# A change to a kernel

A Trainium2 kernel in raw Bass. Each change is traced through the code before it is run; then its result is given, and at the end why.

## The inputs

From the reference program:

~~~python
kernel_name = 'mk_adaln_d1_jaxref_r4_eba5d7'
~~~

The reference program's inputs, by name, type and shape:

~~~text
L0_attn_x: float32 [2, 4096, 256]
L0_attn_ln1_w: float32 [2, 256]
L0_attn_ln2_w: float32 [2, 256]
L0_attn_x_maa: float32 [2, 256]
L0_attn_w_maa: float32 [2, 256]
L0_attn_k_maa: float32 [2, 256]
L0_attn_v_maa: float32 [2, 256]
L0_attn_r_maa: float32 [2, 256]
L0_attn_g_maa: float32 [2, 256]
L0_attn_tm_w1: float32 [2, 256, 160]
L0_attn_tm_w2: float32 [2, 5, 32, 256]
L0_attn_td_w1: float32 [2, 256, 64]
L0_attn_td_w2: float32 [2, 64, 256]
L0_attn_time_decay: float32 [2, 4, 64]
L0_attn_time_first: float32 [2, 4, 64]
L0_attn_Wr: float32 [2, 256, 256]
L0_attn_Wk: float32 [2, 256, 256]
L0_attn_Wv: float32 [2, 256, 256]
L0_attn_Wo: float32 [2, 256, 256]
L0_attn_Wg: float32 [2, 256, 256]
L0_attn_gn_w: float32 [2, 256]
L0_attn_gn_b: float32 [2, 256]
L0_attn_ck_maa: float32 [2, 256]
L0_attn_cr_maa: float32 [2, 256]
L0_attn_cWk: float32 [2, 256, 768]
L0_attn_cWv: float32 [2, 768, 256]
L0_attn_cWr: float32 [2, 256, 256]
L0_attn_ln_out_w: float32 [256]
L0_ffn_w_gate: float32 [704, 256]
L0_ffn_w_up: float32 [704, 256]
L0_ffn_w_down: float32 [256, 704]
L0_c: float32 [2, 256]
L0_wmod: float32 [256, 1536]
~~~

## The kernel

This version passes the check below. Parts that the changes do not touch are left out, as marked.

~~~python
from contextlib import ExitStack
import concourse.bass as bass
from concourse import mybir
ALU = mybir.AluOpType
ACT = mybir.ActivationFunctionType
F32 = mybir.dt.float32
U8 = mybir.dt.uint8
AX = mybir.AxisListType
P = 128
EPS = 1e-5
BLOCK = 16
GROW = 1.0 + 2.0 ** -23
# ... lines 13 to 15 left out
PE, DVE, AC, POOL = "PE", "DVE", "ACT", "POOL"
# ... lines 17 to 58 left out
    if kind in ("lna", "lnb", "turn"):
        return f"{kind}.{arg.rstrip('01')}"
    if kind in ("mf", "lev", "ck", "st", "ov"):
# ... lines 62 to 67 left out
    for engine, text in ORDER.items():
# ... lines 69 to 84 left out
EVENTS = {
# ... lines 86 to 97 left out
def adaln_rwkv_fp4_kernel(nc, a, out):
    B, T, D = a["L0_attn_x"].shape
    L, _, E5 = a["L0_attn_tm_w1"].shape
    E = E5 // 5
    ED = a["L0_attn_td_w1"].shape[2]
    _, H, HS = a["L0_attn_time_decay"].shape
    FF = a["L0_attn_cWk"].shape[2]
    I = a["L0_ffn_w_gate"].shape[0]
    KC = D // P
    HP = P // HS
    NC = B
    TT = NC * P
    N = T // P
    FT = FF // P
    IT = -(-I // P)
    LAST = I - (IT - 1) * P
    KH = 2
    IH = I // KH
    LEVELS = (P // 2).bit_length() - 1
    HH = P // 2
    NB = D // BLOCK
    IB = I // BLOCK
    W = NC * D
# ... lines 121 to 125 left out
    BASE, TOTAL, PLAN, BEFORE, BANK_TOTAL = {}, {}, {}, {}, [0] * 8
# ... lines 127 to 136 left out
        for kind, arg in stages:
# ... lines 138 to 150 left out
    with ExitStack() as ctx:
# ... lines 152 to 164 left out
        wo = sb("wo", [P, L, KC, D])
# ... lines 166 to 170 left out
        downT = sb("downT", [P, IT, D])
# ... lines 172 to 175 left out
        masks = sb("masks", [P, LEVELS, NC * KC * HH // 2], U8)
# ... lines 177 to 182 left out
        xin = sb("xin", [P, NC, D])
        x2 = sb("x2", [P, NC, D])
        hand = each("hand", [P, NC, D])
        xres = each("xres", [P, NC, D])
        xn = each("xn", [P, NC, D], L + 1)
# ... lines 188 to 190 left out
        rk = each("rk", [P, 2, KC, TT])
        lora = each("lora", [P, 2, TT])
        decay_h = each("decay_h", [P, P])
        dec = each("dec", [P, 2, W])
        gg = each("gg", [P, KC, TT])
        tok = each("tok", [P, 3, W])
        att = each("att", [P, HP, NC * KC, HH])
        S = each("S", [P, 2, KC, NC, HS])
        q_out, q_magic, q_s, q_norm, ffn_h = (sb(n, [P, I]) for n in ("q_out", "q_magic", "q_s", "q_norm", "ffn_h"))
        xqT = sb("xqT", [P, KC, TT])
        hqT = sb("hqT", [P, IT, TT])
# ... lines 202 to 213 left out
        xq = q_out
# ... lines 215 to 224 left out
        ru = [mixin[b][:, 0] for b in range(L)]
        rr = [rk[b][:, 0] for b in range(L)]
        kk = [rk[b][:, 1] for b in range(L)]
        k_in = [mixin[b][:, 3] for b in range(L)]
        r_in = [mixin[b][:, 4] for b in range(L)]
        xagain = tok[0][:, 1, :].rearrange("p (c d) -> p c d", c=NC)
        cm_r = [dec[b][:, 0, :] for b in range(L)]
        cm_t = [dec[b][:, 1, :] for b in range(L)]
        relu = [[mixin[b][:, j] for j in range(3)] for b in range(L)]
        flatmix = [mixin[b][:, :, :, :].rearrange("p f k t -> p (f k t)") for b in range(L)]
        def heads(ap):
# ... lines 236 to 241 stand in the diff
            return tots[b][:, W - (W >> (j - 2)):W - (W >> (j - 1))]
        ps_all = ctx.enter_context(nc.psum_tensor("ps_all", [P, 8, 512], F32))
        ps = [ps_all[:, k, :] for k in range(8)]
        ev = {name: {b: sem(f"{name}{b}") for b in range(L + 1) if (name, b) in TOTAL} for name in EVENTS}
        full = [sem(f"bank_full{k}") for k in range(8)]
        free = [sem(f"bank_free{k}") for k in range(8)]
        x_loaded, x_loaded_again, stored = sem("x_loaded"), sem("x_loaded_again"), sem("stored")
        small_loaded, mod_loaded, raw_loaded, weights_loaded = (sem(n) for n in ("small_loaded", "mod_loaded", "raw_loaded", "weights_loaded"))
        consts, su_pe, su_act, su_dve, su_pool, mod_step, wv_step, passed, pe_passed = (
            sem(n) for n in ("consts", "su_pe", "su_act", "su_dve", "su_pool", "mod_step", "wv_step", "passed", "pe_passed"))
        def col(name, l, k):
            n = (VECS.index(name) * L + l) * KC + k
            return vcol[:, n:n + 1]
        def bank(b, kind, arg, use, n=0):
            return ps[PLAN[b, kind, arg, use][0][n]]
# ... lines 257 to 259 left out
        def after(eng, i, name, b, kind, arg, k=None):
            m = EVENTS[name][1] if k is None else k
            eng.wait_ge(ev[name][b], i * TOTAL[name, b] + BASE[name, b, kind, arg] + m)
        def filled(eng, i, b, kind, arg, use):
            ks, n = PLAN[b, kind, arg, use]
            eng.wait_ge(full[ks[0]], i * BANK_TOTAL[ks[0]] + n + 1)
        def emptied(eng, i, b, kind, arg, use):
            ks, n = PLAN[b, kind, arg, use]
            eng.wait_ge(free[ks[0]], (i + 1) * BANK_TOTAL[ks[0]] + n + 1)
        def fill(pe, i, b, kind, arg, use):
            for turns_ago, k, n in BEFORE[b, kind, arg, use]:
                pe.wait_ge(free[k], (i + 1 - turns_ago) * BANK_TOTAL[k] + n + 1)
        Q_EVENTS = ["q_amax", "q_scale", "q_over", "q_recip", "q_norm", "q_neg", "q_abs", "q_sum", "q_grid", "q_out"]
# ... lines 273 to 275 left out
        def free_of(b, kind, arg, use):
            return free[PLAN[b, kind, arg, use][0][0]]
        raw = flat(tok[0])
        su_norm, su_magic, su_out = flatmix[0][:, 0:IT * D], flatmix[1][:, 0:IT * D], flat(tok[1])
        su_amax, su_scl, su_over, su_rcp, su_neg = (x[:, :] for x in (xres[0][:, 0], xres[0][:, 1], xres[1][:, 0], xres[1][:, 1], hand[0][:, 0]))
        lnout, vrows = sx[0][:, 0, :], sx[1][0:NV + B * KC, 0, 0:P]
        fmasks = att[1][:, :, :, :].rearrange("p e g t -> p (e g) t")[:, 0:LEVELS, 0:P // 2]
        SETS = [IT * D, IT * D, KC * I]
# ... lines 284 to 293 left out
        def per_block(x, nb):
            return x[:, 0:nb].unsqueeze(2).broadcast_to([P, nb, BLOCK])
        def quant_norm(v, src, n, am, sc, ov, rc, ng, norm, wait, sig):
# ... lines 297 to 299 left out
            v.tensor_scalar(sc[:, 0:nb], am[:, 0:nb], 1.0 / 6.0, 1e-12, ALU.mult, ALU.max).then_inc(sig["q_scale"], 1)
            wait(v, "q_scale", 1)
            v.tensor_scalar(ov[:, 0:nb], sc[:, 0:nb], GROW, None, ALU.mult).then_inc(sig["q_over"], 1)
            v.tensor_scalar(ng[:, 0:nb], sc[:, 0:nb], -1.0, None, ALU.mult).then_inc(sig["q_neg"], 1)
# ... lines 304 to 306 left out
            v.tensor_tensor(blocks(norm, n), blocks(src, n), per_block(rc, nb), ALU.mult).then_inc(sig["q_norm"], 1)
# ... lines 308 to 310 left out
        def quant_grid(v, n, ng, norm, magic, dst, wait, sig):
# ... lines 312 to 318 left out
            v.tensor_tensor(blocks(dst, n), blocks(norm, n), per_block(ng, nb), ALU.mult).then_inc(sig["q_out"], 1)
# ... lines 320 to 330 left out
        def turns(eng, places, steps):
            def turn(t, there):
# ... lines 333 to 343 left out
        def _(sp):
# ... lines 345 to 351 left out
            for k in range(KC):
                sp.dma_start(flatmix[k][:, 0:6 * D], a["L0_wmod"][k * P:(k + 1) * P, :]).then_inc(mod_loaded, 16)
            sp.dma_start(xin[:, :, :], x_tiles[:, 0]).then_inc(x_loaded, 16)
            sp.sem_inc(stored, 16)
            sp.wait_ge(su_pool, 1)
            for n, name in enumerate(("L0_ffn_w_gate", "L0_ffn_w_up")):
                if n:
                    sp.wait_ge(suq["q_norm"], n)
                sp.dma_start(raw[:, 0:(IT - 1) * D].rearrange("p (j d) -> p j d", d=D),
                             a[name][0:(IT - 1) * P, :].rearrange("(j p) d -> p j d", p=P)).then_inc(raw_loaded, 16)
                sp.dma_start(raw[0:LAST, (IT - 1) * D:IT * D], a[name][(IT - 1) * P:I, :]).then_inc(raw_loaded, 16)
# ... lines 363 to 380 left out
            last = max(lag for _, kind, _, lag in PLACES[POOL] if kind == "dn") - first
# ... lines 382 to 395 left out
        def _(pool):
            pool.memset(raw[:, (IT - 1) * D:IT * D], 0.0).then_inc(su_pool, 1)
            for l in range(L):
                for name, dst in (("L0_attn_tm_w1", tm_w1), ("L0_attn_td_w1", td_w1), ("L0_attn_Wk", wk), ("L0_attn_Wr", wr),
                                  ("L0_attn_Wv", wv), ("L0_attn_Wg", wg), ("L0_attn_Wo", wo), ("L0_attn_cWk", cwk),
                                  ("L0_attn_cWr", cwr), ("L0_attn_cWv", cwv)):
                    pool.dma_start(dst[:, l, :, :], a[name][l].rearrange("(k p) n -> p k n", p=P)).then_inc(weights_loaded, 16)
# ... lines 403 to 406 left out
            pool.memset(ident[:, :], 0.0).then_inc(su_pool, 1)
            pool.memset(fmasks, 1.0).then_inc(su_pool, 1)
            pool.memset(powc[:, :], -0.5).then_inc(su_pool, 1)
            pool.wait_ge(su_pool, 4)
            pool.affine_select(out=ident[:, :], in_=ident[:, :], compare_op=ALU.not_equal, fill=1.0, base=0,
                               pattern=[[-1, P]], channel_multiplier=1).then_inc(consts, 1)
            for j in range(LEVELS):
                half = 1 << j
                m = fmasks[:, j, :].rearrange("p (n h) -> p n h", h=half)
                pool.affine_select(out=m, in_=m, compare_op=ALU.is_ge, fill=0.0, base=0,
                                   pattern=[[-2 * half, P // 2 // half], [0, half]], channel_multiplier=1).then_inc(su_pool, 1)
            pool.wait_ge(su_pool, 4 + LEVELS)
            for j in range(LEVELS):
                half = 1 << j
                m = fmasks[:, j, :].rearrange("p (n h) -> p n h", h=half)
                pool.affine_select(out=m, in_=m, compare_op=ALU.is_ge, fill=0.0, base=half - 1,
                                   pattern=[[2 * half, P // 2 // half], [0, half]], channel_multiplier=-1).then_inc(su_pool, 1)
            pool.wait_ge(su_pool, 4 + 2 * LEVELS)
            pool.wait_ge(consts, 1)
            for q in range(2):
                p, t = slice(q * HH, (q + 1) * HH), slice(q * HH // 2, (q + 1) * HH // 2)
                for n in range(NC * KC):
                    pool.tensor_copy(masks[p, :, n * HH // 2:(n + 1) * HH // 2], fmasks[p, :, t]).then_inc(su_pool, 1)
                    pool.tensor_copy(dmask[p, n, :], ident[p, q * HH:(q + 1) * HH]).then_inc(su_pool, 1)
            pool.wait_ge(su_pool, 4 + 2 * LEVELS + 4 * NC * KC)
            for l in range(L):
                pool.memset(att[l][:, :, :, :], 0.0).then_inc(su_pool, 1)
                pool.memset(S[l][:, :, :, :, :], 0.0).then_inc(su_pool, 1)
# ... lines 435 to 440 stand in the diff
                pool.tensor_tensor(rstd[b][:, :], var[b][:, :], powc[:, 0:NC], ALU.pow).then_inc(ev["ln_rstd"][b], 1)
            def h0(i, b, _):
                if not (isinstance(i, int) and i == 0):
                    after(pool, i - 1, "cm_done", b, "cv", 0)
                after(pool, i, "h_scaled", b, "h0", 0)
                pool.tensor_tensor(xres[b][:, :, :], xn[b][:, :, :], rows[:, :, 0, :], ALU.add)\
                    .then_inc(ev["h_done"][b], 1)
            def shift(i, b, kind, l, stage):
                h = hT[kind, l]
                emptied(pool, i, b, "turn", f"{kind}{l}", "x")
                pool.tensor_tensor(sx[b][:, :, :].rearrange("p k (c t) -> p (k c) t", t=P), h[:, :, :, 0:P].rearrange("p k c t -> p (k c) t"),
                                   h[:, :, :, 1:P + 1].rearrange("p k c t -> p (k c) t"), ALU.subtract).then_inc(ev["shifted"][b], 1)
            def mix(i, b, l):
                shift(i, b, "tm", l, "mix")
            def cmix(i, b, l):
                shift(i, b, "cm", l, "cmix")
            def mf(i, b, lf):
                l, f = lf
                emptied(pool, i, b, "mf", lf, "m")
                m = mixes(b, f).rearrange("p k (c t) -> p (k c) t", t=P)
                pool.tensor_tensor(m, m, hT["tm", l][:, :, :, 1:P + 1].rearrange("p k c t -> p (k c) t"), ALU.add).then_inc(ev["mixed"][b], 1)
            def tot(i, b, l):
                after(pool, i, "decay", b, "pw2", l)
                for j in range(1, LEVELS + 1):
                    if j > 1:
                        after(pool, i, "tots", b, "tot", l, j - 1)
                    t = decays(b, j).rearrange("p (n two) -> p n two", two=2)
# ... lines 468 to 479 stand in the diff
            def gnb(i, b, l):
                after(pool, i, "gn_var", b, "gna", l)
                pool.tensor_tensor(grstd[b][:, :], gvar[b][:, :], powc[:, :], ALU.pow).then_inc(ev["gn_rstd"][b], 1)
            def yt(i, b, l):
                emptied(pool, i, b, "pg", l, "g")
# ... lines 485 to 496 stand in the diff
                pool.wait_ge(stored, i * 16 + 16)
                after(pool, i, "x2_scaled", b, "x2", 0)
                pool.tensor_tensor(x2[:, :, :], xagain, xn[b][:, :, :], ALU.add).then_inc(ev["x2_done"][b], 1)
            def hf(i, b, _):
                after(pool, i, "h_scaled", b, "hf", 0)
                pool.tensor_tensor(xn[b][:, :, :], xn[b][:, :, :], rows[:, :, 3, :], ALU.add)\
                    .then_inc(ev["h_done"][b], 1)
            def dn(i, b, _):
                emptied(pool, i, b, "dn", 0, "o")
                pool.tensor_tensor(x2[:, :, :], x2[:, :, :], xn[b][:, :, :], ALU.add).then_inc(ev["y_done"][b], 1)
            steps = {"lna": lna, "h0": h0, "mix": mix, "cmix": cmix, "mf": mf, "tot": tot, "st": st, "gnb": gnb, "yt": yt,
                     "cv": cv, "x2": x2_, "hf": hf, "dn": dn}
            turns(pool, PLACES[POOL], steps)
        @block.scalar
        def _(act):
            act.wait_ge(su_dve, VCOL)
            act.activation(csig[:, :], vcol[:, NV:NV + B * KC], ACT.Sigmoid).then_inc(su_act, 1)
            for g in range(3):
                quant_abs(act, SETS[g], su_norm, su_magic, suq_wait(g), suq)
                act.wait_ge(su_pe, 3 + g)
                if g < 2:
                    for k in range(KC):
                        dst = (gateT, upT)[g]
                        act.activation(dst[:, k, 0:512], ps[2 * k][:, :], ACT.Copy)
                        act.activation(dst[:, k, 512:I], ps[2 * k + 1][:, 0:I - 512], ACT.Copy).then_inc(su_act, 1)
                else:
                    for t in range(IT // 2):
                        for j in range(2):
                            n = P if 2 * t + j < IT - 1 else LAST
                            act.activation(downT[0:n, 2 * t + j, :], ps[t][0:n, j * D:(j + 1) * D], ACT.Copy).then_inc(su_act, 1)
            def turn(i, b, s):
                kind, l = s[:2], int(s[2])
                h = hT[kind, l]
                filled(act, i, b, "turn", s, "x")
                act.activation(h[:, :, :, 0], h[:, :, :, P], ACT.Copy).then_inc(ev["carried"][b], 1)
                after(act, i, "carried", b, "turn", s)
                for k in range(KC):
                    ins = act.activation(h[:, k, :, 1:P + 1], bank(b, "turn", s, "x")[:, k * TT:(k + 1) * TT].rearrange("p (c t) -> p c t", t=P), ACT.Copy,
                                         scale=col("ln1_w" if kind == "tm" else "ln2_w", l, k))
                ins.then_inc(free_of(b, "turn", s, "x"), 1)
            def mix(i, b, l):
                filled(act, i, b, "mix", l, "m")
                m = bank(b, "mix", l, "m")
                act.activation(lora[b][:, 0, :], m[:, 0:TT], ACT.Tanh)
                act.activation(lora[b][P - E:P, 1, :], m[P - E:P, TT:2 * TT], ACT.Tanh).then_inc(free_of(b, "mix", l, "m"), 1)
            def pw1(i, b, l):
                filled(act, i, b, "pw1", l, "d")
                act.activation(decay_h[b][:, :], bank(b, "pw1", l, "d")[:, 0:P], ACT.Tanh).then_inc(free_of(b, "pw1", l, "d"), 1)
            def move(kind, use, dst, func):
                def step(i, b, arg):
                    filled(act, i, b, kind, arg, use)
                    act.activation(dst(b, arg), bank(b, kind, arg, use)[:, :], func).then_inc(free_of(b, kind, arg, use), 1)
                return step
            def pk(i, b, l):
                filled(act, i, b, "pk", l, "k")
                act.activation(flat(kk[b]), bank(b, "pk", l, "k")[:, :], ACT.Copy).then_inc(free_of(b, "pk", l, "k"), 1)
            def pr(i, b, l):
                filled(act, i, b, "pr", l, "r")
                act.activation(flat(rr[b]), bank(b, "pr", l, "r")[:, :], ACT.Sigmoid).then_inc(free_of(b, "pr", l, "r"), 1)
# ... lines 556 to 558 left out
                ins.then_inc(ev["ru"][b], 1)
            def pg(i, b, l):
                filled(act, i, b, "pg", l, "g")
                act.activation(sig[b], bank(b, "pg", l, "g")[:, :], ACT.Sigmoid).then_inc(ev["gate_sig"][b], 1)
            def pw2(i, b, l):
# ... lines 564 to 567 left out
                ins.then_inc(free_of(b, "pw2", l, "w"), 1)
                emptied(act, i, b, "pw2", l, "w")
                act.activation(wdec[b], flat(e1[b]), ACT.Exp, scale=-1.0).then_inc(ev["decay"][b], 1)
            def ck(i, b, lj):
                r = flat(relu[b][lj[1]])
                filled(act, i, b, "ck", lj, "k")
                act.activation(r, bank(b, "ck", lj, "k")[:, :], ACT.Relu).then_inc(free_of(b, "ck", lj, "k"), 1)
                emptied(act, i, b, "ck", lj, "k")
                act.activation(r, r, ACT.Square).then_inc(ev["relu2"][b], 1)
            def gna(i, b, l):
                filled(act, i, b, "ov", (l, 0), "o")
                act.activation(o_sq[b].rearrange("p (e n) -> p e n", e=HP), banks(b, "ov", (l, 0), "o")[:, :, 0:W // HP], ACT.Square)\
                    .then_inc(ev["gn_sq"][b], 1)
            def yt(i, b, l):
# ... lines 582 to 585 left out
                ins.then_inc(free_of(b, "yt", l, "y"), 1)
            def qa(i, b, arg):
                quant_abs(act, W if arg == "x" else I, q_norm, q_magic, q_wait(i, arg), q_sig)
            def gu(i, b, cu):
                filled(act, i, b, "gu", cu, "g")
                act.activation(q_s[:, cu[1] * IH:(cu[1] + 1) * IH], bank(b, "gu", cu, "g")[:, 0:IH], ACT.Sigmoid)\
                    .then_inc(ev["ffn_sig"][b], 1)
            def ht(i, b, c):
                t = slice(c * P, (c + 1) * P)
                filled(act, i, b, "ht", c, "a")
                act.activation(hqT[:, 0:4, t], bank(b, "ht", c, "a")[:, :].rearrange("p (j t) -> p j t", t=P), ACT.Copy)\
                    .then_inc(free_of(b, "ht", c, "a"), 1)
                filled(act, i, b, "ht", c, "b")
                act.activation(hqT[:, 4, t], bank(b, "ht", c, "b")[:, 0:P], ACT.Copy)
                act.activation(hqT[0:LAST, 5, t], bank(b, "ht", c, "b")[0:LAST, P:2 * P], ACT.Copy)\
                    .then_inc(free_of(b, "ht", c, "b"), 1)
# ... lines 602 to 609 left out
        def _(v):
# ... lines 611 to 614 left out
            v.tensor_tensor(csilu[:, :], vcol[:, NV:NV + B * KC], csig[:, :], ALU.mult).then_inc(su_dve, 1)
# ... lines 616 to 623 left out
            for b in range(B):
# ... lines 625 to 630 left out
                for n in (2, 5):
                    v.tensor_scalar(xn[b][:, 0, :], m(n), 0.0, 2.0, ALU.is_ge, ALU.mult).then_inc(mod_step, 1)
                    v.tensor_scalar(xn[b][:, 1, :], m(n), -1.0, 0.25, ALU.mult, ALU.max).then_inc(mod_step, 1)
# ... lines 634 to 636 left out
                    v.scalar_tensor_tensor(rows[:, b, n, :], xn[b][:, 0, :], -1.0, xn[b][:, 1, :], ALU.add, ALU.mult).then_inc(mod_step, 1)
                    if n == 2:
                        v.wait_ge(mod_step, b * 13 + 8)
                        v.tensor_tensor(rows[:, b, n, :], rows[:, b, n, :], lnout, ALU.mult).then_inc(mod_step, 1)
# ... lines 641 to 652 left out
            v.tensor_scalar(wvsum[:, :], wvsum[:, :], -1.0 / HS, None, ALU.mult).then_inc(wv_step, 1)
            v.wait_ge(wv_step, 2)
            v.tensor_tensor(heads_of_wv, heads_of_wv, wvsum[:, :].unsqueeze(2).broadcast_to([P, L * KC * H, HS]), ALU.add).then_inc(wv_step, 1)
            v.wait_ge(su_act, 1 + 2 * KC + IT)
            for k in range(8):
                v.sem_inc(free[k], BANK_TOTAL[k])
            def lna(i, b, s):
# ... lines 660 to 662 left out
                elif s == "tm0":
                    after(v, i, "h_done", b, "h0", 0)
                elif s[:2] == "cm":
                    emptied(v, i, b, "wo", int(s[2]), "o")
                elif s == "ffn":
                    after(v, i, "x2_done", b, "x2", 0)
                else:
                    after(v, i, "cm_done", b - 1, "cv", b - 1)
                for c in range(NC):
                    v.bn_stats(stats[b][:, c, :], src[:, c, :]).then_inc(ev["ln_stats"][b], 1)
                after(v, i, "ln_stats", b, "lna", s)
                v.sem_inc(passed, 1)
                for c in range(NC):
                    v.bn_aggr(mv[b][:, c, :], stats[b][:, c, :]).then_inc(ev["ln_mv"][b], 1)
                after(v, i, "ln_mv", b, "lna", s)
                v.tensor_scalar(var[b][:, :], mv[b][:, :, 1], EPS, None, ALU.add).then_inc(ev["ln_var"][b], 1)
            def lnb(i, b, s):
                src = ln_source(s)
                after(v, i, "ln_rstd", b, "lna", s)
                for c in range(NC):
                    v.tensor_scalar(xn[b][:, c, :], src[:, c, :], mv[b][:, c, 0:1], rstd[b][:, c:c + 1], ALU.subtract, ALU.mult)\
                        .then_inc(ev["ln_xn"][b], 1)
            def scale_rows(i, b, s, n, event):
                after(v, i, "ln_xn", b, "lnb", s)
                v.tensor_tensor(xn[b][:, :, :], xn[b][:, :, :], rows[:, :, n, :], ALU.mult)\
                    .then_inc(ev[event][b], 1)
# ... lines 689 to 694 left out
            def lerp(b, dst, name, kind, l):
                for k in range(KC):
                    ins = v.scalar_tensor_tensor(rows_of(dst[:, k, :]), rows_of(sx[b][:, k, :]), col(name, l, k), hT[kind, l][:, k, :, 1:P + 1],
                                                 ALU.mult, ALU.add)
                return ins
            def mix(i, b, l):
                after(v, i, "shifted", b, "mix", l)
                lerp(b, mixes(b, 4), "x_maa", "tm", l).then_inc(ev["xxx"][b], 1)
            def mf(i, b, lf):
                l, f = lf
                filled(v, i, b, "mf", lf, "m")
                for k in range(KC):
                    ins = v.scalar_tensor_tensor(mixes(b, f)[:, k, :], bank(b, "mf", lf, "m")[:, k * TT:(k + 1) * TT],
                                                 col(f"{MIXES[f]}_maa", l, k), sx[b][:, k, :], ALU.add, ALU.mult)
                ins.then_inc(free_of(b, "mf", lf, "m"), 1)
            def pg(i, b, l):
                after(v, i, "gate_sig", b, "pg", l)
                v.tensor_tensor(flat(gg[b]), bank(b, "pg", l, "g")[:, :], sig[b], ALU.mult).then_inc(free_of(b, "pg", l, "g"), 1)
            def lev(i, b, lj):
# ... lines 714 to 742 stand in the diff
                after(v, i, "state_decayed", b, "st", lh)
                if half:
                    filled(v, i, b, "ov", (l, 0), "o")
                v.tensor_tensor(S[b][:, 1 - half].rearrange("p k c e -> p (k c e)"), Sdec[b], bank(b, "st", lh, "s")[:, 0:W // 2], ALU.add)\
                    .then_inc(free_of(b, "st", lh, "s"), 1)
            def gna(i, b, l):
                after(v, i, "gn_sq", b, "gna", l)
                v.tensor_reduce(gsum[b][:, :], heads(o_sq[b]), AX.X, ALU.add).then_inc(ev["gn_ssq"][b], 1)
                after(v, i, "gn_ssq", b, "gna", l)
                v.tensor_scalar(gvar[b][:, :], gsum[b][:, :], 1.0 / HS, EPS, ALU.mult, ALU.add).then_inc(ev["gn_var"][b], 1)
            def gnb(i, b, l):
                after(v, i, "gn_rstd", b, "gnb", l)
                v.tensor_tensor(o_nrm[b].rearrange("p (g e s) -> p e g s", e=HP, s=HS),
                                banks(b, "ov", (l, 0), "o")[:, :, 0:W // HP].rearrange("p e (g s) -> p e g s", s=HS),
                                grstd[b][:, :].rearrange("p (e g) -> p e g", e=HP).unsqueeze(3).broadcast_to([P, HP, NC * KC, HS]), ALU.mult)\
                    .then_inc(free_of(b, "ov", (l, 0), "o"), 1)
            def wo_(i, b, l):
                filled(v, i, b, "wo", l, "o")
                v.tensor_tensor(flat(xres[b]), flat(xres[0] if l == 0 else hand[l - 1]), bank(b, "wo", l, "o")[:, :], ALU.add).then_inc(free_of(b, "wo", l, "o"), 1)
            def cmix(i, b, l):
                after(v, i, "shifted", b, "cmix", l)
                lerp(b, k_in[b], "ck_maa", "cm", l).then_inc(ev["cm_in"][b], 1)
                lerp(b, r_in[b], "cr_maa", "cm", l).then_inc(ev["cm_in"][b], 1)
            def cv(i, b, l):
                emptied(v, i, b, "cr", l, "r")
                filled(v, i, b, "cv", l, "v")
                v.tensor_tensor(cm_t[b], bank(b, "cv", l, "v")[:, :], cm_r[b], ALU.mult).then_inc(free_of(b, "cv", l, "v"), 1)
            def qa(i, b, arg):
                src, n = (flat(xn[b]), W) if arg == "x" else (ffn_h, I)
                if arg == "x":
                    after(v, i, "h_done", b, "hf", 0)
                else:
                    emptied(v, i, b, "gu", (arg, KH - 1), "u")
                quant_norm(v, src, n, amax, scl, over, rcp, neg, q_norm, q_wait(i, arg), q_sig)
            def qc(i, b, arg):
                quant_grid(v, W if arg == "x" else I, neg, q_norm, q_magic, q_out, q_wait(i, arg), q_sig)
            def gu(i, b, cu):
                s = slice(cu[1] * IH, (cu[1] + 1) * IH)
                after(v, i, "ffn_sig", b, "gu", cu)
                v.tensor_tensor(ffn_h[:, s], bank(b, "gu", cu, "g")[:, 0:IH], q_s[:, s], ALU.mult).then_inc(free_of(b, "gu", cu, "g"), 1)
                filled(v, i, b, "gu", cu, "u")
                emptied(v, i, b, "gu", cu, "g")
                v.tensor_tensor(ffn_h[:, s], ffn_h[:, s], bank(b, "gu", cu, "u")[:, 0:IH], ALU.mult).then_inc(free_of(b, "gu", cu, "u"), 1)
            def dn(i, b, _):
                filled(v, i, b, "dn", 0, "o")
                v.tensor_tensor(xn[b][:, :, :], bank(b, "dn", 0, "o")[:, :].rearrange("p (c d) -> p c d", d=D),
                                rows[:, :, 5, :], ALU.mult).then_inc(free_of(b, "dn", 0, "o"), 1)
            steps = {"lna": lna, "lnb": lnb, "h0": h0, "x2": x2_, "hf": hf, "mix": mix, "mf": mf, "pg": pg, "lev": lev,
                     "st": st, "gna": gna, "gnb": gnb, "wo": wo_, "cmix": cmix, "cv": cv, "qa": qa, "qc": qc,
                     "gu": gu, "dn": dn}
            turns(v, PLACES[DVE], steps)
        @block.tensor
        def _(pe):
# ... lines 796 to 805 left out
            for g in range(3):
                pe.wait_ge(suq["q_out"], g + 1)
# ... lines 808 to 810 left out
                if g < 2:
                    for k in range(KC):
                        for j in range(IT):
                            n = P if j < IT - 1 else LAST
                            ins = pe.transpose(ps[2 * k + j // 4][:, j % 4 * P:j % 4 * P + n], q[0:n, j * D + k * P:j * D + (k + 1) * P],
                                               ident[0:n, 0:n])
                else:
                    for j in range(IT):
                        n = P if j < IT - 1 else LAST
                        for k in range(KC):
                            ins = pe.transpose(ps[j // 2][0:n, j % 2 * D + k * P:j % 2 * D + (k + 1) * P],
                                               q[:, k * I + j * P:k * I + j * P + n], ident[:, :])
                ins.then_inc(su_pe, 1)
            pe.wait_ge(weights_loaded, WEIGHTS)
            pe.wait_ge(consts, CONSTS)
            pe.wait_ge(su_dve, MODROWS)
# ... lines 827 to 858 stand in the diff
                for k in range(KC):
                    ins = pe.matmul(m[P - E:P, TT:2 * TT], tm_w1[:, l, k, P:P + E], mixes(b, 4)[:, k, :], start=(k == 0), stop=(k == KC - 1))
# ... lines 861 to 896 stand in the diff
                        ins = pe.matmul(bank(b, "pw2", l, "w", c)[:, m * P:(m + 1) * P], td_w2[p, l, m * P:(m + 1) * P], decay_h[b][p, :],
                                        start=True, stop=True)
                ins.then_inc(full_of(b, "pw2", l, "w"), 1)
            TILES = [(0, 0), (1, 1), (0, 1), (1, 0)]
# ... lines 901 to 916 stand in the diff
                                p, t, n = slice(e * HS, (e + 1) * HS), slice(c * P + q * HH, c * P + (q + 1) * HH), (c * KC + k) * HH
                                pe.matmul(bank(b, "lev", lj, "a", e)[q * HH:(q + 1) * HH, n:n + HH], kk[b][p, k, t], ru[b][p, k, t],
                                          start=True, stop=True)
                for c in range(NC):
                    for k in range(KC):
                        for e, q in TILES:
                            p, t, n = slice(e * HS, (e + 1) * HS), slice(c * P + q * HH, c * P + (q + 1) * HH), base + (c * KC + k) * HH // 2
                            odd = rr[b][p, k, t].rearrange("p (n two h) -> p n two h", two=2, h=half)[:, :, 1, :]
                            ins = pe.matmul(bank(b, "lev", lj, "a", e)[q * HH:(q + 1) * HH, n:n + HH // 2].rearrange("p (n h) -> p n h", h=half),
                                            kk[b][p, k, t], odd, start=True, stop=True)
                ins.then_inc(full_of(b, "lev", lj, "a"), 1)
# ... lines 928 to 945 stand in the diff
                    for h in range(H):
                        k, p = head(h)
                        s = slice(c * D + h * HS, c * D + (h + 1) * HS)
                        ins = pe.matmul(bank(b, "st", lh, "s")[p, (k * NC + c) * HS:(k * NC + c + 1) * HS], ktok[b][t, s], vv[b][t, s],
                                        start=True, stop=True)
                ins.then_inc(full_of(b, "st", lh, "s"), 1)
# ... lines 952 to 958 stand in the diff
                        for k in range(KC):
                            for e in range(HP):
                                for q in range(2):
                                    p, n, s = slice(q * HH, (q + 1) * HH), (c * KC + k) * HS, c * D + (k * HP + e) * HS
                                    ins = pe.matmul(bank(b, "ov", lh, "o", e)[p, n:n + HS], att[b][p, e, c * KC + k, :], vv[b][p, s:s + HS],
                                                    start=(c == 0 and k == 0), stop=False, skip_group_check=True)
                    ins.then_inc(ev["scores_out"][b], 1)
                else:
                    after(pe, i, "scores_out", b, "kt", l)
                    after(pe, i, "rk_lev", b, "lev", (l, LEVELS))
                    emptied(pe, i, b, "st", (l, 0), "s")
                    pe.sem_inc(pe_passed, 1)
                    for c in range(NC):
                        for k in range(KC):
                            for e, q in TILES:
                                p, t, n = slice(e * HS, (e + 1) * HS), c * P + q * HH, (c * KC + k) * HS
                                ins = pe.matmul(bank(b, "ov", (l, 0), "o", e)[q * HH:(q + 1) * HH, n:n + HS], rr[b][p, k, t:t + HH],
# ... lines 976 to 991 stand in the diff
                        ins = pe.matmul(bank(b, "ck", lj, "k")[:, m * TT:(m + 1) * TT], cwk[:, l, k, n:n + P], k_in[b][:, k, :],
# ... lines 993 to 1037 stand in the diff
                     "lev": lev, "kt": kt, "st": st, "ov": ov, "yt": yt, "wo": wo_, "ck": ck, "cr": cr, "cv": cv, "xt": xt, "gu": gu,
                     "ht": ht, "dn": dn}
            turns(pe, PLACES[PE], steps)
_OUTS = [((2, 4096, 256), "float32")]
def kernel(**inputs):
    import numpy as _np
    import concourse.bacc as _bacc
    from concourse import mybir as _mybir
    from concourse.bass_utils import run_bass_kernel_spmd as _run
    nc = _bacc.Bacc("TRN2", target_bir_lowering=False, num_devices=1)
    arrays, args = {}, {}
    for name, value in inputs.items():
# ... lines 1050 to 1057 left out
~~~

## The check

Each version is built for the chip and then run in the instruction-level simulator with its race detector on. The run must end, and the outputs must be finite and agree with the reference within bounds. A version can fail by a data race, a semaphore race, a deadlock, NaN or inf, wrong values, a read of memory that it has not written, or a refusal by the build. The simulator fills memory that was never written with NaN and refuses most reads of bytes that still belong to an earlier tile.

## Change 1, to the kernel above

~~~diff
--- before.py
+++ after.py
@@ -236,6 +236,8 @@
             return ap.rearrange("p (h e) -> p h e", e=HS)
         def rows_of(ap):
             return ap.rearrange("p (c t) -> p c t", c=NC)
+        def score_columns(j):
+            return NC * KC * HH if j % 2 else NC * KC * (HH + HH // 2)
         def decays(b, j):
             if j == 1:
                 return wdec[b]
@@ -435,6 +437,9 @@
                 for kind in ("tm", "cm"):
                     pool.memset(hT[kind, l][:, :, :, P:P + 1], 0.0).then_inc(su_pool, 1)
             pool.wait_ge(su_pool, 4 + 2 * LEVELS + 4 * NC * KC + 4 * L)
+            pool.memset(hqT[LAST:P, IT - 1, :], 0.0).then_inc(su_pool, 1)
+            pool.memset(downT[LAST:P, IT - 1, :], 0.0).then_inc(su_pool, 1)
+            pool.wait_ge(su_pool, 6 + 2 * LEVELS + 4 * NC * KC + 4 * L)
             pool.memset(gsum[0][:, :], 0.0).then_inc(consts, 2)
             def lna(i, b, s):
                 after(pool, i, "ln_var", b, "lna", s)
@@ -468,12 +473,12 @@
                     pool.tensor_tensor(decays(b, j + 1), t[:, :, 0], t[:, :, 1], ALU.mult).then_inc(ev["tots"][b], 1)
             def st(i, b, lh):
                 l, half = lh
+                if not half and not (isinstance(i, int) and i == 0):
+                    emptied(pool, i - 1, b, "st", (l, 1), "s")
                 if half:
                     emptied(pool, i, b, "st", (l, 0), "s")
                 else:
                     after(pool, i, "tots", b, "tot", l)
-                if not half and not (isinstance(i, int) and i == 0):
-                    emptied(pool, i - 1, b, "st", (l, 1), "s")
                 t = decays(b, LEVELS + 1).rearrange("p (g two) -> p g two", two=2)[:, :, half]
                 pool.tensor_tensor(Sdec[b].rearrange("p (g e) -> p g e", e=HS), S[b][:, half].rearrange("p k c e -> p (k c) e"),
                                    t.unsqueeze(2).broadcast_to([P, KC * NC, HS]), ALU.mult).then_inc(ev["state_decayed"][b], 1)
@@ -485,12 +490,12 @@
                 emptied(pool, i, b, "yt", l, "y")
                 pool.tensor_tensor(o_T[b], o_T[b], gg[b][:, :, :], ALU.mult).then_inc(ev["gated"][b], 1)
             def cv(i, b, l):
-                emptied(pool, i, b, "cv", l, "v")
                 if not (isinstance(i, int) and i == 0):
                     if l + 1 < L:
                         emptied(pool, i - 1, b + 1, "wo", l + 1, "o")
                     else:
                         after(pool, i - 1, "ln_xn", FFN, "lnb", "out")
+                emptied(pool, i, b, "cv", l, "v")
                 pool.tensor_tensor(flat(hand[b]), flat(xres[b]), cm_t[b], ALU.add).then_inc(ev["cm_done"][b], 1)
             def x2_(i, b, _):
                 pool.wait_ge(x_loaded_again, i * 16 + 16)
@@ -714,29 +719,42 @@
                 l, j = lj
                 half = 1 << (j - 1)
                 n = HH // 2 // half
-                filled(v, i, b, "lev", lj, "a")
                 a = banks(b, "lev", lj, "a")
                 if j == 1:
                     after(v, i, "decay", b, "pw2", l)
                 else:
                     after(v, i, "tots", b, "tot", l, j - 1)
-                rko = rk[b][:, :, :, :].rearrange("p a k t -> p (a k t)")[:, half:2 * W - half]\
-                    .rearrange("p (a m) -> p a m", a=2)
-                rko = rko[:, :, :].rearrange("p a (m h) -> p a m h", h=half)[:, :, 0::2, :]
+                filled(v, i, b, "lev", lj, "a")
+                base = score_columns(j)
+                data = a[:, :, base:base + NC * KC * HH // 2]
+                odd = att[b][:, :, :, :].rearrange("p e g t -> p e (g t)")
+                mask = masks[:, j - 1, :]
+                rko = rk[b][:, :, :, :].rearrange("p a k t -> p (a k t)")[:, half:2 * W - half].rearrange("p (a m) -> p a m", a=2)
                 t = decays(b, j).rearrange("p (n a) -> p a n", a=2)
-                v.tensor_tensor(rko, rko, t.unsqueeze(3).broadcast_to([P, 2, W // 2 // half, half]), ALU.mult).then_inc(ev["rk_lev"][b], 1)
-                base = 0
+                if half == 1:
+                    rko = rko[:, :, 0::2]
+                    odd = odd[:, :, 1::2]
+                    mask = mask.unsqueeze(1).broadcast_to([P, HP, NC * KC * HH // 2])
+                elif half == 2:
+                    rko = rko.rearrange("p a (m h) -> p a m h", h=half)[:, :, 0::2, :]
+                    t = t.unsqueeze(3).broadcast_to([P, 2, W // 2 // half, half])
+                    odd = odd.rearrange("p e (n two h) -> p e two h n", two=2, h=half)[:, :, 1]
+                    mask = mask.rearrange("p (n h) -> p h n", h=half).unsqueeze(1).broadcast_to([P, HP, half, NC * KC * n])
+                    data = data.rearrange("p e (n h) -> p e h n", h=half)
+                else:
+                    rko = rko.rearrange("p a (m h) -> p a m h", h=half)[:, :, 0::2, :]
+                    t = t.unsqueeze(3).broadcast_to([P, 2, W // 2 // half, half])
+                    odd = odd.rearrange("p e (n two h) -> p e n two h", two=2, h=half)[:, :, :, 1, :]
+                    mask = mask.rearrange("p (n h) -> p n h", h=half).unsqueeze(1).broadcast_to([P, HP, NC * KC * n, half])
+                    data = data.rearrange("p e (n h) -> p e n h", h=half)
+                v.tensor_tensor(rko, rko, t, ALU.mult).then_inc(ev["rk_lev"][b], 1)
                 if j == 1:
-                    base = NC * KC * HH
                     v.copy_predicated(att[b][:, :, :, :].rearrange("p e g t -> p e (g t)"),
                                       dmask[:, :, :].rearrange("p g t -> p (g t)").unsqueeze(1).broadcast_to([P, HP, NC * KC * HH]),
                                       a[:, :, 0:NC * KC * HH]).then_inc(ev["diag"][b], 1)
                     after(v, i, "diag", b, "tot", l)
                     v.sem_inc(passed, 1)
-                dst = att[b][:, :, :, :].rearrange("p e g (n two h) -> p e (g n) two h", two=2, h=half)[:, :, :, 1, :]
-                mask = masks[:, j - 1, :].rearrange("p (n h) -> p n h", h=half).unsqueeze(1).broadcast_to([P, HP, NC * KC * n, half])
-                data = a[:, :, base:base + NC * KC * HH // 2].rearrange("p e (n h) -> p e n h", h=half)
-                v.copy_predicated(dst, mask, data).then_inc(free_of(b, "lev", lj, "a"), 1)
+                v.copy_predicated(odd, mask, data).then_inc(free_of(b, "lev", lj, "a"), 1)
             def st(i, b, lh):
                 l, half = lh
                 filled(v, i, b, "st", lh, "s")
@@ -827,32 +845,30 @@
             pe.wait_ge(wv_step, 3)
             pe.wait_ge(su_act, 1 + 2 * KC + IT)
             def turn_tiles(i, b, kind, arg, use, src):
-                fill(pe, i, b, kind, arg, use)
                 for k in range(KC):
                     for c in range(NC):
                         ins = pe.transpose(bank(b, kind, arg, use)[:, k * TT + c * P:k * TT + (c + 1) * P],
                                            src[:, c * D + k * P:c * D + (k + 1) * P], ident[:, :])
                 ins.then_inc(full_of(b, kind, arg, use), 1)
             def channels_first(i, b, kind, arg, use, w, x):
-                fill(pe, i, b, kind, arg, use)
                 for m in range(KC):
                     for k in range(KC):
                         ins = pe.matmul(bank(b, kind, arg, use)[:, m * TT:(m + 1) * TT], w[:, k, m * P:(m + 1) * P], x[:, k, :],
                                         start=(k == 0), stop=(k == KC - 1))
                 ins.then_inc(full_of(b, kind, arg, use), 1)
             def tokens_first(i, b, kind, arg, use, w, x):
-                fill(pe, i, b, kind, arg, use)
                 for c in range(NC):
                     for k in range(KC):
                         ins = pe.matmul(bank(b, kind, arg, use)[:, c * D:(c + 1) * D], x[:, k, c * P:(c + 1) * P], w[:, k, :],
                                         start=(k == 0), stop=(k == KC - 1))
                 ins.then_inc(full_of(b, kind, arg, use), 1)
             def turn(i, b, s):
+                fill(pe, i, b, "turn", s, "x")
                 after(pe, i, "ln_xn", b, "lnb", s)
                 turn_tiles(i, b, "turn", s, "x", flat(xn[b]))
             def mix(i, b, l):
+                fill(pe, i, b, "mix", l, "m")
                 after(pe, i, "xxx", b, "mix", l)
-                fill(pe, i, b, "mix", l, "m")
                 m = bank(b, "mix", l, "m")
                 for k in range(KC):
                     pe.matmul(m[:, 0:TT], tm_w1[:, l, k, 0:P], mixes(b, 4)[:, k, :], start=(k == 0), stop=(k == KC - 1))
@@ -861,36 +877,40 @@
                 ins.then_inc(full_of(b, "mix", l, "m"), 1)
             def mf(i, b, lf):
                 l, f = lf
+                fill(pe, i, b, "mf", lf, "m")
                 if f == 0:
                     emptied(pe, i, b, "mix", l, "m")
-                fill(pe, i, b, "mf", lf, "m")
                 w, x = (tm_w2a[f * E:(f + 1) * E, l, :], lora[b][f * E:(f + 1) * E, 0, :]) if f < 4 else (tm_w2b[P - E:P, l, :], lora[b][P - E:P, 1, :])
                 for k in range(KC):
                     ins = pe.matmul(bank(b, "mf", lf, "m")[:, k * TT:(k + 1) * TT], w[:, k * P:(k + 1) * P], x, start=True, stop=True)
                 ins.then_inc(full_of(b, "mf", lf, "m"), 1)
             def pw1(i, b, l):
+                fill(pe, i, b, "pw1", l, "d")
                 after(pe, i, "mixed", b, "mf", (l, 0))
-                fill(pe, i, b, "pw1", l, "d")
                 for k in range(KC):
                     for c in range(NC):
                         ins = pe.matmul(bank(b, "pw1", l, "d")[c * ED:(c + 1) * ED, 0:P], td_w1[:, l, k, :], mixes(b, 0)[:, k, c * P:(c + 1) * P],
                                         start=(k == 0), stop=(k == KC - 1))
                 ins.then_inc(full_of(b, "pw1", l, "d"), 1)
             def pk(i, b, l):
+                fill(pe, i, b, "pk", l, "k")
                 after(pe, i, "mixed", b, "mf", (l, 1))
                 channels_first(i, b, "pk", l, "k", wk[:, l], mixes(b, 1))
             def pv(i, b, l):
+                fill(pe, i, b, "pv", l, "v")
                 after(pe, i, "mixed", b, "mf", (l, 2))
                 tokens_first(i, b, "pv", l, "v", wv[:, l], mixes(b, 2))
             def pr(i, b, l):
+                fill(pe, i, b, "pr", l, "r")
                 after(pe, i, "mixed", b, "mf", (l, 3))
                 channels_first(i, b, "pr", l, "r", wr[:, l], mixes(b, 3))
             def pg(i, b, l):
+                fill(pe, i, b, "pg", l, "g")
                 after(pe, i, "mixed", b, "mf", (l, 4))
                 channels_first(i, b, "pg", l, "g", wg[:, l], mixes(b, 4))
             def pw2(i, b, l):
+                fill(pe, i, b, "pw2", l, "w")
                 emptied(pe, i, b, "pw1", l, "d")
-                fill(pe, i, b, "pw2", l, "w")
                 for m in range(KC):
                     for c in range(NC):
                         p = slice(c * ED, (c + 1) * ED)
@@ -901,16 +921,17 @@
             def lev(i, b, lj):
                 l, j = lj
                 half = 1 << (j - 1)
+                base = score_columns(j)
                 if j == 1:
+                    fill(pe, i, b, "lev", lj, "a")
                     emptied(pe, i, b, "pk", l, "k")
                     after(pe, i, "ru", b, "pr", l)
                 else:
+                    if j > 2:
+                        emptied(pe, i, b, "lev", (l, j - 2), "a")
                     after(pe, i, "rk_lev", b, "lev", (l, j - 1))
-                fill(pe, i, b, "lev", lj, "a")
                 pe.sem_inc(pe_passed, 1)
-                base = 0
                 if j == 1:
-                    base = NC * KC * HH
                     for c in range(NC):
                         for k in range(KC):
                             for e, q in TILES:
@@ -928,18 +949,18 @@
             def head(h):
                 return h // HP, slice(h % HP * HS, (h % HP + 1) * HS)
             def kt(i, b, l):
+                fill(pe, i, b, "kt", l, "k")
                 after(pe, i, "rk_lev", b, "lev", (l, LEVELS))
-                fill(pe, i, b, "kt", l, "k")
                 for c in range(NC):
                     for k in range(KC):
                         ins = pe.transpose(bank(b, "kt", l, "k")[:, c * D + k * P:c * D + (k + 1) * P], kk[b][:, k, c * P:(c + 1) * P], ident[:, :])
                 ins.then_inc(full_of(b, "kt", l, "k"), 1)
             def st(i, b, lh):
                 l, half = lh
+                fill(pe, i, b, "st", lh, "s")
                 if not half:
                     emptied(pe, i, b, "pv", l, "v")
                     emptied(pe, i, b, "kt", l, "k")
-                fill(pe, i, b, "st", lh, "s")
                 pe.sem_inc(pe_passed, 1)
                 t = slice(half * HH, (half + 1) * HH)
                 for c in range(NC):
@@ -952,7 +973,7 @@
             def ov(i, b, lh):
                 l, half = lh
                 if not half:
-                    emptied(pe, i, b, "lev", (l, LEVELS), "a")
+                    emptied(pe, i, b, "pv", l, "v")
                     fill(pe, i, b, "ov", lh, "o")
                     pe.sem_inc(pe_passed, 1)
                     for c in range(NC):
@@ -976,16 +997,18 @@
                                                 S[b][p, q, k, c, :], start=False, stop=(c == NC - 1 and k == KC - 1), skip_group_check=True)
                     ins.then_inc(full_of(b, "ov", (l, 0), "o"), 1)
             def yt(i, b, l):
+                fill(pe, i, b, "yt", l, "y")
                 emptied(pe, i, b, "ov", (l, 0), "o")
                 turn_tiles(i, b, "yt", l, "y", o_nrm[b])
             def wo_(i, b, l):
+                fill(pe, i, b, "wo", l, "o")
                 after(pe, i, "gated", b, "yt", l)
                 tokens_first(i, b, "wo", l, "o", wo[:, l], o_T[b])
             def ck(i, b, lj):
                 l, j = lj
+                fill(pe, i, b, "ck", lj, "k")
                 if j == 0:
                     after(pe, i, "cm_in", b, "cmix", l, 1)
-                fill(pe, i, b, "ck", lj, "k")
                 for m in range(2):
                     for k in range(KC):
                         n = (2 * j + m) * P
@@ -993,45 +1016,46 @@
                                         start=(k == 0), stop=(k == KC - 1))
                 ins.then_inc(full_of(b, "ck", lj, "k"), 1)
             def cr(i, b, l):
+                fill(pe, i, b, "cr", l, "r")
                 after(pe, i, "cm_in", b, "cmix", l, 2)
                 tokens_first(i, b, "cr", l, "r", cwr[:, l], r_in[b])
             def cv(i, b, l):
+                fill(pe, i, b, "cv", l, "v")
                 after(pe, i, "relu2", b, "ck", (l, 2))
-                fill(pe, i, b, "cv", l, "v")
                 for c in range(NC):
                     for t in range(FT):
                         ins = pe.matmul(bank(b, "cv", l, "v")[:, c * D:(c + 1) * D], relu[b][t // 2][:, t % 2, c * P:(c + 1) * P], cwv[:, l, t, :],
                                         start=(t == 0), stop=(t == FT - 1))
                 ins.then_inc(full_of(b, "cv", l, "v"), 1)
             def xt(i, b, _):
+                fill(pe, i, b, "xt", 0, "x")
                 after(pe, i, "q_out", b, "qc", "x")
                 turn_tiles(i, b, "xt", 0, "x", xq)
             def gu(i, b, cu):
                 c, u = cu
-                if cu == (0, 0):
-                    emptied(pe, i, b, "xt", 0, "x")
                 for use, w in (("g", gateT), ("u", upT)):
                     fill(pe, i, b, "gu", cu, use)
+                    if cu == (0, 0) and use == "g":
+                        emptied(pe, i, b, "xt", 0, "x")
                     for k in range(KC):
                         ins = pe.matmul(bank(b, "gu", cu, use)[:, 0:IH], xqT[:, k, c * P:(c + 1) * P], w[:, k, u * IH:(u + 1) * IH],
                                         start=(k == 0), stop=(k == KC - 1))
                     ins.then_inc(full_of(b, "gu", cu, use), 1)
             def ht(i, b, c):
-                after(pe, i, "q_out", b, "qc", c)
                 for use, js in (("a", range(4)), ("b", range(4, IT))):
                     fill(pe, i, b, "ht", c, use)
+                    if use == "a":
+                        after(pe, i, "q_out", b, "qc", c)
                     for j in js:
                         n = P if j < IT - 1 else LAST
                         ins = pe.transpose(bank(b, "ht", c, use)[0:n, j % 4 * P:(j % 4 + 1) * P], q_out[:, j * P:j * P + n], ident[:, :])
                     ins.then_inc(full_of(b, "ht", c, use), 1)
             def dn(i, b, _):
-                for c in range(NC):
-                    emptied(pe, i, b, "ht", c, "b")
                 fill(pe, i, b, "dn", 0, "o")
+                emptied(pe, i, b, "ht", 1, "b")
                 for c in range(NC):
                     for j in range(IT):
-                        n = P if j < IT - 1 else LAST
-                        ins = pe.matmul(bank(b, "dn", 0, "o")[:, c * D:(c + 1) * D], hqT[0:n, j, c * P:(c + 1) * P], downT[0:n, j, :],
+                        ins = pe.matmul(bank(b, "dn", 0, "o")[:, c * D:(c + 1) * D], hqT[:, j, c * P:(c + 1) * P], downT[:, j, :],
                                         start=(j == 0), stop=(j == IT - 1))
                 ins.then_inc(full_of(b, "dn", 0, "o"), 1)
             steps = {"turn": turn, "mix": mix, "mf": mf, "pw1": pw1, "pk": pk, "pr": pr, "pv": pv, "pg": pg, "pw2": pw2,
~~~

### Trace

1. Hunks in order.
 - `score_columns(j)` is new: a PSUM column base chosen by parity of `j`.
 - Pool setup adds two memsets of `hqT[LAST:P, IT-1]` and `downT[LAST:P, IT-1]` with `su_pool` increments and a wait.
 - Pool `st` and `cv` swap wait order.
 - DVE `lev` waits `filled` later, reads PSUM at the new base, and reshapes `rko`, `odd`, `mask`, `data`.
 - PE moves `fill` from the three helpers into the callers and ahead of other waits.
 - PE `lev` calls `fill` only at `j == 1`; for `j > 2` it waits `emptied` of level `j - 2`.
 - PE `ov` half 0 trades the wait on the last level for one on `pv`.
 - `gu` and `ht` reorder waits; `dn` drops the `ht` 0 wait and contracts over all 128 partitions in the last tile.

2. Setup memsets. At the preceding wait `su_pool` holds 4 + 2·LEVELS + 4·NC·KC + 4L: four early increments, two per level, 2·4·2 = 16 copies (4·NC·KC with NC = KC = 2), four per layer. Two more give the 6 in the new wait. Then `pool.memset(gsum[0]...).then_inc(consts, 2)` follows, and PE waits `consts` at `CONSTS`. So `dn` reads zeros in rows LAST to 127 under both names, while ACT writes only `hqT[0:LAST, 5, t]` and `downT[0:n, ...]`. The zero rows add 0·0. `I` is 704 in the input list, hence the start partition LAST is 64; start-partition legality of the memset is not settled here.

3. Moved fills. `turn_tiles` serves `turn`, `yt`, `xt`; each has its `fill`. `channels_first` serves `pk`, `pr`, `pg`; `tokens_first` serves `pv`, `wo_`, `cr`; all have theirs. Waits on one queue with no work between them commute as to when the work behind them starts, here where the semaphores only rise. The same argument covers Pool `st` and `cv`, `gu`, and `ht`.

4. `dn`: is `hqT` for chunk 0 complete? ACT writes chunk 0 and then chunk 1, and the final increment is on the last copy of chunk 1. The Trainium skill's PSUM page calls the ScalarE queue strict FIFO, and `act.activation(hqT[:, 4, t], ...)` already relies on the following copy's increment. The retained wait on chunk 1 covers chunk 0.

5. DVE `lev` shapes. W = 512, HH = 64, so a score plane holds NC·KC·HH = 256 columns and its odd part 128.
 - `half` 1: `rko` spans 1022 values, 2 × 511, and stride 2 gives 2 × 256; `t` is 2 × 256; `odd`, `mask`, `data` are each 2 × 128.
 - `half` 2: 2 × 510, 255 pairs, every second gives 128, so 2 × 128 × 2; `t` broadcasts to the same. `odd` is 2 × 2 × 64 with order (e, h, n); `mask` is `half` × NC·KC·16 = 2 × 64; `data` is permuted alike.
 - `half` 32 at `j` = 6: n = 1; `odd` is 2 × 4 × 32, as are `mask` and `data`.
 One PSUM tensor is read per instruction. Values and shapes agree with the old forms.

6. Columns. `score_columns(1)` = 256, giving 256 to 383, beside the diagonal scores in 0 to 255. `score_columns(2)` = 4·96 = 384, giving 384 to 511. Odd levels return to 256. All end within 512 fp32, one bank, and PE and DVE use the same function. Addresses of neighbouring levels are disjoint.

7. Is level `j` ordered after DVE's reading of level `j - 1`? PE at `j` = 2 waits only `after(pe, i, "rk_lev", b, "lev", (l, 1))`. On DVE, `rk_lev` is raised by `v.tensor_tensor(rko, rko, t, ALU.mult)`. After that instruction DVE still runs the diagonal `copy_predicated` from `a[:, :, 0:256]`, and then the one from 256 to 383, which raises `free`. PE may therefore write columns 384 to 511 while both copies read. Formerly `fill(pe, i, b, "lev", lj, "a")` stood there.

8. Middle trip, `j` = 4: PE waits `emptied` for level 2 and `rk_lev` of level 3. DVE's level 3 copy of columns 256 to 383 follows its `rk_lev` and may be running while PE writes 384 to 511. At `j` = 6 the same holds against level 5.

9. Do these columns lie in one bank? The lines building `PLAN` are left out. If consecutive levels share a bank pair, as the alternating columns and the single `fill` imply, PE writes and DVE reads meet in the same bank and all four quadrants (`q` 0 and 1 cover partitions 0 to 127). The Trainium skill says TensorE writing and VectorE reading one bank and quadrant together is a collision, at disjoint columns too, and that guarding must be by bank. If instead the plan gives level 2 another pair, its `fill` is gone and `rk_lev` of level 1 does not establish that pair's previous reader finished. Neither reading leaves a line ordering the access.

10. `ov` half 0 reads `att[b]`, written by the last level's copy. The explicit `emptied` for `(l, LEVELS)` is gone. `fill(pe, i, b, "ov", lh, "o")` closes this only if `ov` reuses the level banks; `kt`'s `rk_lev` wait precedes the last copy and does not help. The deciding plan lines are left out. `vv` is covered by the new `pv` wait.

11. Weighing. Values, zero padding and moved waits hold. The first fault met is level 2 of the decay scores: PE writes the bank beside columns DVE is still copying, with no semaphore between. The overlap recurs at every level in every turn and needs no rare timing, since `rk_lev` releases PE just before DVE's two reads. The `ov` read of `att` is only possible. The uncertainty is whether the checker judges PSUM by bank or by bytes; with disjoint bytes the second would let it through. The forecast is a PSUM bank conflict.

Verdict before the run: it fails with a data race (chance of passing: 42 in 100).

### Result

The version failed with a data race.

~~~text
PsumBankConflict: PSUM bank conflict (core 0): PE WRITE(ps_all) and the earlier DVE READ(ps_all) both use PSUM bank 0, partitions 0-31, and nothing orders them: the earlier instruction is DVE instruction #92 and engine PE is only synchronized with DVE instructions through #91.
Prior Instruction I-1650 : DVE CopyPredicated out=[dt.float32@att0_set:[[512, 128], [1, 512]]] in=[dt.uint8@dmask_set:[[256, 128], [0, 2], [1, 256]], dt.float32@ps_all_set:[[4096, 128], [512, 2], [1, 256]]]  update:S[diag0]++1
Current Instruction I-3201 :  PE Matmult out=[dt.float32@ps_all_set+384:[[4096, 64], [1, 32]]] in=[dt.float32@rk0_set+2:[[1024, 64], [4, 16], [1, 2]], dt.float32@rk0_set+512:[[1024, 64], [1, 64]]] start_tensor_calc=True stop_tensor_calc=True tile_size=(64, 64) tile_position=(0, 0) 
~~~

## Trying a fix

Step 7 found it: PE I-3201 is the level 2 write at column 384 of bank 0, DVE I-1650 (#92) the diagonal copy of columns 0 to 255, and `rk_lev` is #91. Every level needs its `fill`. Step 10's dropped `att` wait is mended too.

~~~diff
--- before.py
+++ after.py
@@ -923,11 +923,9 @@
                 half = 1 << (j - 1)
                 base = score_columns(j)
+                fill(pe, i, b, "lev", lj, "a")
                 if j == 1:
-                    fill(pe, i, b, "lev", lj, "a")
                     emptied(pe, i, b, "pk", l, "k")
                     after(pe, i, "ru", b, "pr", l)
                 else:
-                    if j > 2:
-                        emptied(pe, i, b, "lev", (l, j - 2), "a")
                     after(pe, i, "rk_lev", b, "lev", (l, j - 1))
                 pe.sem_inc(pe_passed, 1)
@@ -974,4 +972,5 @@
                 l, half = lh
                 if not half:
+                    emptied(pe, i, b, "lev", (l, LEVELS), "a")
                     emptied(pe, i, b, "pv", l, "v")
                     fill(pe, i, b, "ov", lh, "o")
~~~

`fill` at each level waits for the bank's preceding reader, which raises `free` only after DVE's last copy, so both level 1 reads precede the level 2 write. The passing version had the same `fill` and the same `ov` wait, so neither should deadlock. What remains is a fault that the first one hid, likely in the padded `dn` operands or in a left-out line that relied on a dropped wait. Chance of passing: 85 in 100.

The patched version passed the check.

The pass confirms that `fill` at each level orders PE behind DVE's copies; the patched version was not run on a chip. "Every level needs its `fill`" is too strong: a wait on `emptied` of level `j - 1` would likely do. What `fill` waits on rests on the left-out `BEFORE`. The patch cures the fault and gives up the overlap of adjacent levels, which the bank rule forbids even at the disjoint columns of `score_columns`. The `ov` wait may be surplus.

## Why change 1 failed

The deciding rule is the message's own, by bank and partitions; the Trainium skill's PSUM page gives the same rule, per bank and quadrant. Before the change, `fill` stood at every level, and the bank's `free` is raised by the level's last `copy_predicated`, behind all its reads. A chip would be harmed when the two accesses overlap: that page reports errors and wrong read data, disjoint columns included.

The trace in hindsight. The forecast was right, and step 7 decided it.

Step 11 is false in "recurs at every level": level 1 keeps its `fill`, so the missing wait affects levels 2 to 6, five of six. Its "DVE's two reads" holds only for level 1, since the `diag` copy runs only at `j == 1`; each later level has one read after `rk_lev`.

Step 9 rested on the left-out `PLAN`; the message settles that levels 1 and 2 share bank 0. It also settles step 11's doubt: banks are judged, not bytes.

Step 10's possible fault, `ov` reading `att[b]` without the wait on the last level, also rested on left-out lines. The patched version restores that wait, so its pass leaves step 10 open. Its "only if" is too narrow: any earlier PE wait for the increment of a DVE compute instruction (not a `sem_inc`) that comes after the last level's copy would close the gap too, whichever bank it is for. Step 2 left open whether the start partition LAST is legal; the patched version keeps both memsets and passed, so the build accepts it.

To carry over. When a change replaces a bank-free wait with an event and relies on disjoint PSUM columns, check that the event is raised no earlier than the completion of the reader's last read of the bank and quadrants that will be written, because TensorE writes and VectorE reads must be ordered by bank and quadrant, not by column.
